# A change to a kernel

A Trainium2 kernel in raw Bass. Each change is traced through the code before it is run; then its result is given, and at the end why.

## The inputs

From the reference program:

~~~python
kernel_name = 'mk_seq_preln_d1_jaxref_r4_f7f46e'
_drawn_inputs = setup_inputs
def setup_inputs(seed: int=0):
    np.random.seed(seed)
    _w = jnp.asarray
    def _L0_attn_setup():
        import jax, jax.numpy as jnp
        import numpy as np
        B, S, D, N = (16, 512, 256, 16)
        key = jax.random.key(seed)
        ks = jax.random.split(key, 8)
        sc = lambda d: 1.0 / np.sqrt(d)
        return {'x': jax.random.normal(ks[0], (B, S, D), jnp.float32), 'WA': jax.random.normal(ks[1], (N, D), jnp.float32) * sc(D), 'WB': jax.random.normal(ks[2], (N, D), jnp.float32) * sc(D), 'WC': jax.random.normal(ks[3], (D, N), jnp.float32) * sc(N), 'WD': jax.random.normal(ks[4], (D, D), jnp.float32) * sc(D), 'bD': jax.random.normal(ks[5], (D,), jnp.float32) * 0.01, 'Wg': jax.random.normal(ks[6], (D, D), jnp.float32) * sc(D), 'bg': jax.random.normal(ks[7], (D,), jnp.float32) * 0.01}
    _L0_attn_in = _L0_attn_setup()
    def _L0_ffn_setup():
        import jax, jax.numpy as jnp
        import numpy as np
        B, S, H = (2, 512, 256)
        E, K, F_EXP, F_SHARED = (16, 2, 128, 256)
        key = jax.random.key(seed)
        ks = jax.random.split(key, 9)
        sc = 1.0 / np.sqrt(H)
        scf = 1.0 / np.sqrt(F_EXP)
        scfs = 1.0 / np.sqrt(F_SHARED)
        return {'x': jax.random.normal(ks[0], (B, S, H), dtype=jnp.float32), 'router_w': jax.random.normal(ks[1], (H, E), dtype=jnp.float32) * sc, 'gate_w': jax.random.normal(ks[2], (E, H, F_EXP), dtype=jnp.float32) * sc, 'up_w': jax.random.normal(ks[3], (E, H, F_EXP), dtype=jnp.float32) * sc, 'down_w': jax.random.normal(ks[4], (E, F_EXP, H), dtype=jnp.float32) * scf, 'shared_gate_w': jax.random.normal(ks[5], (H, F_SHARED), dtype=jnp.float32) * sc, 'shared_up_w': jax.random.normal(ks[6], (H, F_SHARED), dtype=jnp.float32) * sc, 'shared_down_w': jax.random.normal(ks[7], (F_SHARED, H), dtype=jnp.float32) * scfs}
    _L0_ffn_in = _L0_ffn_setup()
    _d = {'L0_attn_x': _L0_attn_in['x'], 'L0_attn_WA': _L0_attn_in['WA'], 'L0_attn_WB': _L0_attn_in['WB'], 'L0_attn_WC': _L0_attn_in['WC'], 'L0_attn_WD': _L0_attn_in['WD'], 'L0_attn_bD': _L0_attn_in['bD'], 'L0_attn_Wg': _L0_attn_in['Wg'], 'L0_attn_bg': _L0_attn_in['bg'], 'L0_ffn_router_w': _L0_ffn_in['router_w'], 'L0_ffn_gate_w': _L0_ffn_in['gate_w'], 'L0_ffn_up_w': _L0_ffn_in['up_w'], 'L0_ffn_down_w': _L0_ffn_in['down_w'], 'L0_ffn_shared_gate_w': _L0_ffn_in['shared_gate_w'], 'L0_ffn_shared_up_w': _L0_ffn_in['shared_up_w'], 'L0_ffn_shared_down_w': _L0_ffn_in['shared_down_w']}
    _x0 = _d['L0_attn_x']
    _d['L0_attn_x'] = jax.random.normal(jax.random.fold_in(jax.random.key(seed), 1), (16, 512, 256), dtype=_x0.dtype)
    del _x0
    return _d
def setup_inputs(seed=0):
    import zlib
    import numpy as np
    out = dict(_drawn_inputs(seed))
    spreads = {}
    factors = {'L0_attn_bD': 7.758, 'L0_attn_bg': 8.0}
    for name, (base, spread) in spreads.items():
        noise = np.random.default_rng([zlib.crc32(name.encode()), seed]).standard_normal(out[name].shape)
        drawn = base * np.exp(spread * noise) if base else spread * noise
        out[name] = jnp.asarray(drawn.astype(out[name].dtype))
    for name, factor in factors.items():
        out[name] = (out[name] * factor).astype(out[name].dtype)
    return out
~~~

## The kernel

This version passes the check below. Parts that the changes do not touch are left out, as marked.

~~~python
from contextlib import ExitStack
import concourse.bass as bass
from concourse import mybir
ALU = mybir.AluOpType
ACT = mybir.ActivationFunctionType
AX_X = mybir.AxisListType.X
F32 = mybir.dt.float32
F32R = mybir.dt.float32r
BF16 = mybir.dt.bfloat16
I32 = mybir.dt.int32
U32 = mybir.dt.uint32
P = 128
EPS = 1e-5
RSQRT_SEED = 1597463007.0
def preln_gated_scan_and_routed_experts(nc, x, wa_t, wb_t, wc_t, wgd_t, bias, router_w, gate_w, up_w, down_w,
                                        shared_gu, shared_down, out):
    B, S, D = x.shape
    N = wa_t.shape[1]
    E = router_w.shape[1]
    F = gate_w.shape[2]
    TOP = 2
    T = B * S
    KC = D // P
    J = S // P
    REGION = T + P
    ROWS = E // 2 * REGION
    HALF = 2 * (-(-(T // P + E - 1) // 8) * 4)
    PAIRS = HALF
    TILES = 2 * PAIRS
    GU = KC * 2 * F
    NOWHERE = 2 ** 30
    W = 16
    SLOTS = 4
    RING = 8
    META0, H2, META1, ROW = D, D + 4, 2 * D + 4, 2 * D + 8
    assert D == KC * P and F == P and D == 2 * F and E == B and E % 2 == 0 and GU == 2 * D and B == 16
    assert HALF <= P and HALF % 8 == 0 and SLOTS * J == 2 * RING
    best_rows = nc.dram_tensor("best_rows", (ROWS, META1), F32, kind="Internal").ap()
# ... lines 39 to 42 left out
    with ExitStack() as ctx:
        def sb(name, shape, dt=F32):
            return ctx.enter_context(nc.sbuf_tensor(name, shape, dt))
        def psum(name, shape, dt=F32):
            return ctx.enter_context(nc.psum_tensor(name, shape, dt))
        def sem(name):
            return ctx.enter_context(nc.semaphore(name))
        ring = sb("ring", [P, SLOTS * J, ROW])
        ident = sb("ident", [P, P])
# ... lines 52 to 55 left out
        ones = sb("ones", [P, P], BF16)
        chosen_sum = sb("chosen_sum", [P, J, TOP, E], BF16)
        slot0 = sb("slot0", [P, 2, J], I32)
        result_row = sb("result_row", [P, J], I32)
        starts = sb("starts", [1, TOP * P], I32)
        weights_at = sb("weights_at", [1, TILES], I32)
        per_expert = sb("per_expert", [P, 4, TOP, E])
        growth = sb("growth", [P, 4, TOP, E])
        grown = sb("grown", [P, 4, TOP, E])
# ... lines 65 to 78 stand in the diff
        xn = sb_a("xn", [P, J, D])
        wab = [sb_a(f"wab{a}", [P, KC, P], F32R) for a in range(2)]
# ... lines 81 to 115 left out
        late = raw_w[:].rearrange("q e w -> q (e w)")
        def staged(b, size, at=0):
# ... lines 118 to 122 left out
        raw_wrt, zeros = staged(5, KC * E), staged(5, S, S)
# ... lines 124 to 132 stand in the diff
        repeated = sb("repeated", [P, TOP * P])
        repeats = sb("repeats", [P, TOP, P], I32)
        target = sb("target", [P, RING, 2], I32)
# ... lines 136 to 140 left out
        misc = psum("misc", [P, 512])
# ... lines 142 to 144 left out
        raw_w_in = sem("raw_w_in")
# ... lines 146 to 155 left out
        raw_down_in = sem("raw_down_in")
        w_hi_ready = sem("w_hi_ready")
        w_lo_ready = sem("w_lo_ready")
        wd_hi_ready = sem("wd_hi_ready")
        wd_lo_ready = sem("wd_lo_ready")
# ... lines 161 to 176 left out
        c_done = sem("c_done")
        c_ready = sem("c_ready")
        xc_ready = sem("xc_ready")
        gated_ready = sem("gated_ready")
        x1_ready = sem("x1_ready")
# ... lines 182 to 195 left out
        slots_ready = sem("slots_ready")
# ... lines 197 to 199 left out
        probs_ready = sem("probs_ready")
# ... lines 201 to 208 left out
        id_ready = sem("id_ready")
        result_row_ready = sem("result_row_ready")
        sent0 = [sem(f"sent0{i}") for i in range(4)]
        sent1 = [sem(f"sent1{i}") for i in range(4)]
        count_done = sem("count_done")
# ... lines 214 to 219 stand in the diff
        bt_done = sem("bt_done")
# ... lines 221 to 238 left out
        def wait_apart(eng, semaphore, value):
            eng.wait_ge(semaphore, value)
            eng.nop(nofuse=True)
        def known(s, least):
            return not isinstance(s, int) or s >= least
# ... lines 244 to 258 left out
        def _(sp):
            def load_x(b, m, n):
                if known(b, SLOTS):
                    wait_apart(sp, xc_ready, 2 * (b - SLOTS) + 2)
                sp.dma_start(xs[:, J * m:J * m + J, :], x_blocks[:, b, :, :]).then_inc(x_in[m], W)
            def load_expert(e):
                gate_up = raw_w[:, bass.ds(e, 1), :].rearrange("q e (c g f) -> q e c g f", c=KC, g=2)[:, 0]
                sp.dma_start(gate_up[:, :, 0, :], gate_w[e].rearrange("(c q) f -> q c f", q=P)).then_inc(raw_w_in, W)
                sp.dma_start(gate_up[:, :, 1, :], up_w[e].rearrange("(c q) f -> q c f", q=P)).then_inc(raw_w_in, W)
                sp.dma_start(raw_down[:, bass.ds(e, 1), :], down_w[e][:, None, :]).then_inc(raw_down_in, W)
# ... lines 269 to 286 left out
            load_x(3, 3, 0)
            def fill(rows, at, end, semaphore):
                regions = rows.rearrange("(g r) d -> r g d", r=REGION)
                nowhere = fill_rows[:, None, at:end].to_broadcast([P, E // 2, end - at])
                sp.dma_start(regions[0:P], nowhere).then_inc(semaphore, W)
                sp.dma_start(regions[REGION - P:REGION], nowhere).then_inc(semaphore, W)
            wait_apart(sp, const_ready, 1)
            fill(second_rows, H2, ROW, filled)
            fill(best_rows, 0, META1, filled)
# ... lines 296 to 307 stand in the diff
                wait_apart(sp, sent0[m], W * J * B // SLOTS)
                if m < SLOTS - 1:
                    wait_apart(sp, sent1[m], W * J * B // SLOTS)
            regs = [sp.alloc_register(f"row_reg{m}") for m in range(8)]
# ... lines 312 to 320 stand in the diff
            def load_sums(q, r, at):
                for h in range(2):
                    sp.dma_start(ring[:, 2 * r + h, 0:D], sums[bass.ds(at[h], P), :]).then_inc(sums_in[r], W)
            for i in range(2):
                at = starts_of(8 * i)
# ... lines 326 to 332 stand in the diff
                    for m in range(4):
                        wait_apart(sp, by_sent[4 * g + m], 2 * W * i)
                        load_best(8 * i + 4 * g + m, 4 * g + m, at[2 * m:2 * m + 2])
            n = HALF // 16
            for g in range(2):
                at = starts_of(P + 8 * g)
                for m in range(4):
                    wait_apart(sp, by_sent[4 * g + m], 2 * W * n)
# ... lines 341 to 355 left out
        def _(pe):
            def transposes(bank, at, src, sem_, n=1):
                for k, s in enumerate(src):
                    last = pe.transpose(bank[:, at + P * k:at + P * k + P], s, ident[:])
                last.then_inc(sem_, n)
            def three_passes(dst, lhs, rhs, depth=KC):
                steps = [(a, b, c) for a, b in PASSES for c in range(depth)]
                for m, (a, b, c) in enumerate(steps):
                    last = pe.matmul(dst, lhs(a, c), rhs(b, c), start=m == 0, stop=m == len(steps) - 1)
# ... lines 365 to 374 left out
            def half(s, m, n):
                f, k = s + 1, s
                front, back, tail = has_front(s), has_back(s), known(s, 1)
                last = isinstance(s, int) and s == B
                last_back = isinstance(s, int) and s == B - 1
# ... lines 380 to 392 left out
                def projected(bank, at, g):
                    two = bank[:].rearrange("q (j d) -> q j d", j=2)
                    pe.matmul(two, ones[:], bias_parts[:, None, at:at + D].to_broadcast([P, 2, D]), start=True, stop=False)
                    for h in range(2):
                        rows = slice((2 * g + h) * P, (2 * g + h + 1) * P)
                        for a, b in PASSES:
                            for c in range(KC):
                                end = pe.matmul(two[:, h], xT[a][:, c, rows], wgd[b][:, c, at:at + D], start=False,
                                                stop=at == 0 and h == 1 and (a, b, c) == (1, 0, KC - 1))
                    return end
                def recurrent(g):
# ... lines 404 to 412 left out
                    for onto, start in ((zv[1], False), (c_bank[g], True)):
                        for h in range(2):
                            at = (2 * g + h) * P
                            end = pe.matmul(onto[:, h * D:(h + 1) * D], state_parts[0:96, at:at + P], wc_parts[0:96, :],
                                            start=start, stop=start or h == 1)
                    end.then_inc(c_done, 1)
                def ranks_of(b):
# ... lines 420 to 425 left out
                    for j in range(J):
                        last = pe.matmul(ranks, ones[:], chosen_sum[:, j:j + 1].to_broadcast([P, J, TOP, E]),
# ... lines 428 to 451 left out
                if front:
# ... lines 453 to 458 left out
                    three_passes(misc[:], lambda a, c: wab[a][:, c, :], lambda b, c: xT[b][:, c, :]).then_inc(ab_done, 1)
# ... lines 460 to 462 left out
                if tail and not last:
# ... lines 464 to 466 left out
                if front:
# ... lines 468 to 473 stand in the diff
                if back:
# ... lines 475 to 479 left out
                if back:
                    pe.wait_ge(h2T_ready, 2 * k + 2)
                    if tail:
# ... lines 483 to 487 left out
                    for j in range(J):
                        for a in range(2):
                            for c in range(KC):
                                end = pe.matmul(misc[:, j * 2 * E:(j + 1) * 2 * E], h2T[a][:, c, j * P:(j + 1) * P],
# ... lines 492 to 508 left out
                if last_back:
                    pe.wait_ge(sum_ready, B)
                    pe.wait_ge(rank_out, B)
                    for j in range(J):
                        end = pe.matmul(misc[:, 0:TOP * E], ones[:], chosen_sum[:, j].rearrange("q k e -> q (k e)"),
                                        start=j == 0, stop=j == J - 1)
                    end.then_inc(count_done, 1)
                if back:
                    shared_up(1)
            pe.wait_ge(const_ready, 1)
# ... lines 519 to 529 stand in the diff
                                 start=True, stop=True)
            last.then_inc(count_done, 1)
            gate_up_w = [w.rearrange("q e w -> q (e w)") for w in (w_hi[:], w_lo[:])]
            down_parts = [w.rearrange("q e d -> q (e d)") for w in (wd_hi[:], wd_lo[:])]
            btr, bgu, bth, bdn = (tr[0], tr[1]), (zv[0], zv[1]), (cb, misc), (gu, dn)
            regs = [pe.alloc_register(f"weight_reg{k}") for k in range(12)]
            def rows_transposed(q, r, n):
                p = r % 2
                pe.wait_ge(rows_in[r], 2 * W * (n + 1))
# ... lines 539 to 542 left out
            def gate_up(q, p, at):
# ... lines 544 to 546 left out
                for h in range(2):
                    last = three_passes(bgu[p][:, h * 2 * F:(h + 1) * 2 * F],
# ... lines 549 to 556 left out
            def down(q, p, at):
# ... lines 558 to 560 left out
                for h in range(2):
                    last = three_passes(bdn[p][:, h * D:(h + 1) * D], lambda a, c: b_innerT[a][:, p, h * P:(h + 1) * P],
                                        lambda b, c: down_parts[b][:, bass.ds(at[h], D)], depth=1)
                last.then_inc(bdn_done, 1)
            def eight_pairs(i, last=False):
                for g in range(2):
# ... lines 567 to 569 left out
                    pe.load(use, weights_at[0:1, bass.ds(16 * i + 8 * g - behind, 8 + behind)])
                    at = [pe.snap(w, min_val=0, max_val=(E - 1) * D) for w in use]
                    for m in range(4):
# ... lines 573 to 575 left out
                        if not (last and r == 7):
                            rows_transposed(q + 1, (r + 1) % 8, i + (r == 7))
# ... lines 578 to 585 stand in the diff
                return at
            pe.wait_ge(tab_ready, 2)
            rows_transposed(0, 0, 0)
            eight_pairs(0)
            with pe.Fori(1, PAIRS // 8 - 1) as i:
                eight_pairs(i)
            at = eight_pairs(PAIRS // 8 - 1, last=True)
# ... lines 593 to 596 left out
        def _(act):
# ... lines 598 to 600 left out
            def turned_out(dst, bank, g, done):
                act.activation(dst[:, :, g * 2 * P:(g + 1) * 2 * P].rearrange("q c (h t) -> q h c t", h=2),
                               bank[:].rearrange("q (h c t) -> q h c t", h=2, c=KC), ACT.Copy).then_inc(done, 1)
            def inner_hi(k, c):
# ... lines 605 to 607 left out
                act.activation(innerT[0][:, c, :], act_s[:, c, :], ACT.Copy).then_inc(innerT_hi, 1)
            def half(s, m, n):
                f, k = s + 1, s
# ... lines 611 to 630 stand in the diff
                        act.wait_ge(x1_ready, 2 * f + g)
                    act.activation(gate_t[:], zv[0][:].rearrange("q (j d) -> q j d", j=2), ACT.Tanh,
                                   scale=0.5).then_inc(gate_ready, 1)
                def c_out(g):
                    act.wait_ge(c_done, 2 * f + g + 1)
                    if known(f, 1) or g:
                        act.wait_ge(x1_ready, 2 * f + g)
                    act.activation(x_c[:], c_bank[g][:].rearrange("q (j d) -> q j d", j=2), ACT.Copy).then_inc(c_ready, 1)
# ... lines 639 to 643 left out
                def h2(j):
                    row = ring[:, J * m + j, :]
                    normalise(row[:, H2:META1], row[:, 0:D], j, h2_ready)
                def states_out(q):
                    act.activation(state_parts[q:q + N, :], states[:], ACT.Copy).then_inc(states_hi, 1)
# ... lines 649 to 651 left out
                if front:
                    act.wait_ge(ab_done, f + 1)
                    if known(f, 1):
# ... lines 655 to 667 stand in the diff
                    if known(f, 1):
                        act.wait_ge(c_done, 2 * f)
# ... lines 670 to 686 left out
                if back:
                    if known(k, 1):
                        act.wait_ge(up_done, 2 * k)
# ... lines 690 to 696 stand in the diff
                if back:
                    silu_out(0)
                if xn_next:
                    act.wait_ge(c_done, 2 * f + 2)
# ... lines 701 to 703 left out
                if back:
                    act.wait_ge(below_ready, 2 * k + 2)
                    if known(k, 1):
                        act.wait_ge(probs_ready, k)
# ... lines 708 to 714 stand in the diff
            wgd_in = raw_wgd.rearrange("q (c n) -> q c n", c=KC)
            act.activation(wgd[0][:, :, 0:D], wgd_in[:, :, 0:D], ACT.Copy).then_inc(attn_hi, 1)
            act.activation(wgd[0][:, :, D:2 * D], wgd_in[:, :, D:2 * D], ACT.Copy, scale=-1.0).then_inc(attn_hi, 1)
            act.activation(wc_hi, raw_wc, ACT.Copy).then_inc(attn_hi, 1)
            act.activation(wc_parts[0:64, :], raw_wc[0:64, :], ACT.Copy).then_inc(attn_hi, 1)
            act.activation(state_parts[:], zeros, ACT.Copy).then_inc(attn_hi, 1)
# ... lines 721 to 763 left out
        def _(dve):
# ... lines 765 to 801 left out
            table_steps = (
# ... lines 803 to 814 left out
                lambda: dve.tensor_tensor(off, tile_no[:].to_broadcast([P, TOP]), tiles_before, ALU.subtract),
                lambda: dve.tensor_tensor(limit, limit, room[:, :, 0], ALU.add),
                lambda: dve.scalar_tensor_tensor(over, off, float(P), limit, ALU.mult, ALU.subtract),
                lambda: dve.scalar_tensor_tensor(off, off, float(P), limit, ALU.mult, ALU.min),
                lambda: dve.scalar_tensor_tensor(off, way, 1.0, off, ALU.add, ALU.mult),
                lambda: dve.tensor_scalar(table_cols[:, 2:4], expert, float(E - 1), float(D), ALU.min, ALU.mult),
                lambda: dve.tensor_tensor(table_cols[:, 0:2], off, first, ALU.add),
                lambda: dve.tensor_scalar(past, expert, float(E), float(P), ALU.is_ge, ALU.mult),
# ... lines 823 to 836 stand in the diff
                                         bank[:].rearrange("q (h c t) -> q h c t", h=2, c=KC),
                                         dst[0][:, :, at].rearrange("q c (h t) -> q h c t", h=2).bitcast(F32), ALU.subtract)
            def half(s, m, n):
                f, k, p = s + 1, s, m % 2
                mf, nf, mt = (m + 1) % 4, n + (m == 3), (m + 3) % 4
                front, back, tail = has_front(s), has_back(s), known(s, 1)
                last = isinstance(s, int) and s == B
                last_back = isinstance(s, int) and s == B - 1
# ... lines 845 to 890 left out
                def count(b):
# ... lines 892 to 907 left out
                def odds_of(b):
                    dve.wait_ge(prob_step, 5 * b + 2)
                    dve.scalar_tensor_tensor(odds[:], under[:], 1.0, odds[:], ALU.add, ALU.mult).then_inc(prob_step, 1)
                def odds_total(b):
                    dve.wait_ge(prob_step, 5 * b + 3)
                    dve.tensor_reduce(odds_sum[:], odds[:, :, 0:E], AX_X, ALU.add).then_inc(prob_step, 1)
                def best_weight(b, r):
                    dve.wait_ge(prob_step, 5 * b + 4)
                    dve.reciprocal(ring[:, J * r:J * r + J, META0 + 1], odds_sum[:]).then_inc(prob_step, 1)
# ... lines 917 to 936 stand in the diff
                    for i in range(NEWTON):
# ... lines 938 to 943 stand in the diff
                    newton_op(s + 2, p, 9)
                if front:
                    dve.wait_ge(decay_ready, f + 1)
                    dve.tensor_tensor_scan(states[:], states[:], misc[32:32 + N, :], 0.0,
# ... lines 948 to 954 stand in the diff
                if front:
# ... lines 956 to 974 stand in the diff
                    places_from_base(k - 1)
                    places_chosen(k - 1)
                if front:
# ... lines 978 to 993 stand in the diff
                        turned_rest(h2T, tr[g], g).then_inc(h2T_ready, 1)
                if front:
                    y_stats(0)
                    y_stats(1)
                    y_means(0)
# ... lines 999 to 1006 stand in the diff
                    dve.tensor_reduce(logits[:], both, AX_X, ALU.add).then_inc(logits_ready, 1)
# ... lines 1008 to 1029 left out
                if back:
# ... lines 1031 to 1033 left out
                    dve.tensor_tensor(chosen[:], expert_of_col[:, None, None, :].to_broadcast([P, J, TOP, E]),
                                      best_at[:, :, 0:TOP][:, :, :, None].to_broadcast([P, J, TOP, E]),
                                      ALU.is_equal).then_inc(chosen_ready, 1)
                if front:
                    if back:
                        dve.wait_ge(h2_ready, J * k + J)
                    if xn_next:
                        dve.wait_ge(xn_ready, J * (s + 3))
# ... lines 1042 to 1050 stand in the diff
                    dve.wait_ge(xT_hi, 2 * (s + 2) + 1)
                    turned_rest(xT, tr[0], 0).then_inc(xT_ready, 1)
# ... lines 1053 to 1065 left out
                if last_back:
                    places(k)
                    count(k)
# ... lines 1069 to 1077 stand in the diff
                    ln1_stats(b, b, 0, j)
                for j in range(J):
# ... lines 1080 to 1103 left out
            dve.tensor_tensor(wab[1][:], raw_wab.rearrange("q (c n) -> q c n", c=KC), wab[0][:].bitcast(F32),
                              ALU.subtract).then_inc(attn_lo, 1)
            wgd_in = raw_wgd.rearrange("q (c n) -> q c n", c=KC)
            dve.tensor_tensor(wgd[1][:, :, 0:D], wgd_in[:, :, 0:D], wgd[0][:, :, 0:D].bitcast(F32),
                              ALU.subtract).then_inc(attn_lo, 1)
            dve.scalar_tensor_tensor(wgd[1][:, :, D:2 * D], wgd_in[:, :, D:2 * D], -1.0, wgd[0][:, :, D:2 * D].bitcast(F32),
                                     ALU.mult, ALU.subtract).then_inc(attn_lo, 1)
            dve.tensor_tensor(wc_parts[64:96, :], raw_wc[64:96, :], wc_hi[64:96, :].bitcast(F32),
                              ALU.subtract).then_inc(attn_lo, 1)
            for g in range(2):
                dve.wait_ge(xT_hi, g + 1)
                turned_rest(xT, tr[g], g).then_inc(xT_ready, 1)
# ... lines 1116 to 1126 stand in the diff
                dve.tensor_tensor(bx[1][:, p, :], tr[p][:], bx[0][:, p, :].bitcast(F32), ALU.subtract).then_inc(bx_lo, 1)
            def inner_rest(q, p):
                dve.wait_ge(bh_hi, q + 1)
                dve.tensor_tensor(b_innerT[1][:, p, :], (cb, misc)[p][:, 0:2 * F], b_innerT[0][:, p, :].bitcast(F32),
                                  ALU.subtract).then_inc(bh_ready, 1)
            def results_out(q, r, n, second):
                dve.wait_ge(bdn_done, q + 1)
# ... lines 1134 to 1140 stand in the diff
                    ins = dve.scalar_tensor_tensor(y[:, r, h, :], (gu, dn)[r % 2][:, h * D:(h + 1) * D], row[:, at:at + 1],
                                                   row[:, 0:D], ALU.mult, ALU.add)
                ins.then_inc(by_ready, 1)
            def pair(q, r, n, second, last=False):
                p = r % 2
                if not last:
# ... lines 1147 to 1153 left out
                dve.tensor_tensor(b_inner[:, p, :].rearrange("q (h f) -> q h f", h=2), gu_bank(p)[:, :, F:2 * F],
# ... lines 1155 to 1161 stand in the diff
            dve.tensor_tensor(repeated[:], repeated[:], zv[0][:, 0:TOP * P], ALU.is_lt).then_inc(repeat_step, 1)
# ... lines 1163 to 1183 left out
        def _(pool):
# ... lines 1185 to 1226 left out
            def half(s, m, n):
                f, k = s + 1, s
                mf, mt = (m + 1) % 4, (m + 3) % 4
                front, back, tail = has_front(s), has_back(s), known(s, 1)
                last = isinstance(s, int) and s == B
                def x_plus_c(g):
                    wait_apart(pool, c_ready, 2 * f + g + 1)
                    pool.tensor_tensor(x_c[:], xs[:, J * mf + 2 * g:J * mf + 2 * g + 2, :], x_c[:],
                                       ALU.add).then_inc(xc_ready, 1)
                def inner_lo(b, c):
                    wait_apart(pool, innerT_hi, 2 * b + c + 1)
                    pool.tensor_tensor(innerT[1][:, c, :], act_s[:, c, :], innerT[0][:, c, :].bitcast(F32),
                                       ALU.subtract).then_inc(innerT_ready, 1)
                def send_second(j):
                    pool.indirect_dma_start(
# ... lines 1242 to 1257 stand in the diff
                if tail:
                    wait_apart(pool, slots_ready, 2 * k)
                    wait_apart(pool, probs_ready, k)
                    wait_apart(pool, id_ready, k)
# ... lines 1262 to 1281 stand in the diff
                    if known(k, 1):
                        wait_apart(pool, result_row_ready, k)
                    pool.tensor_copy(ring[:, J * m:J * m + J, META1].bitcast(I32), result_row[:]).then_inc(id_ready, 1)
                    wait_apart(pool, id_ready, k + 1)
                    pool.tensor_scalar(result_row[:], result_row[:], S, None, ALU.add).then_inc(result_row_ready, 1)
                    wait_apart(pool, under_ready, k + 1)
                    if known(k, 1):
                        wait_apart(pool, probs_ready, k)
# ... lines 1290 to 1349 left out
~~~

## The check

Each version is built for the chip and then run in the instruction-level simulator with its race detector on. The run must end, and the outputs must be finite and agree with the reference within bounds. A version can fail by a data race, a semaphore race, a deadlock, NaN or inf, wrong values, a read of memory that it has not written, or a refusal by the build. The simulator fills memory that was never written with NaN and refuses most reads of bytes that still belong to an earlier tile.

## Change 1, to the kernel above

~~~diff
--- before.py
+++ after.py
@@ -65,14 +65,13 @@
         room = sb("room", [P, TOP, E + 1])
         of_tile = sb("of_tile", [P, 8, TOP])
         table_cols = sb("table_cols", [P, 8])
-        bx = [sb(f"bx{a}", [P, 2, 2 * KC * P], F32R) for a in range(2)]
-        b_innerT = [sb(f"b_innerT{a}", [P, 2, 2 * P], F32R) for a in range(2)]
         wd_hi = sb("wd_hi", [P, E, D], F32R)
         part_a = ctx.enter_context(ExitStack())
         def sb_a(name, shape, dt=F32):
             return part_a.enter_context(nc.sbuf_tensor(name, shape, dt))
         raw_w = sb_a("raw_w", [P, E, GU])
         raw_down = sb_a("raw_down", [P, E, D])
+        w_hi_early = sb_a("w_hi_early", [P, E // 2, GU], F32R)
         xs = sb_a("xs", [P, SLOTS * J, D])
         wgd = [sb_a(f"wgd{a}", [P, KC, 2 * D], F32R) for a in range(2)]
         xT = [sb_a(f"xT{a}", [P, KC, S], F32R) for a in range(2)]
@@ -124,9 +123,12 @@
         wc_hi = h2T[0][:, 0, 0:D]
         place_i = act_s[:, 0, 0:2 * J * TOP * E].bitcast(I32).rearrange("q (a w e) -> q a w e", a=2, e=E)
         growth_i = act_s[:, 1, 0:2 * TOP * E].bitcast(I32).rearrange("q (a k e) -> q a k e", a=2, k=TOP)
+        assert E // 2 * GU == SLOTS * J * D
         w_lo = sb("w_lo", [P, E, GU], F32R)
         wd_lo = sb("wd_lo", [P, E, D], F32R)
         w_hi = sb("w_hi", [P, E, GU], F32R)
+        bx = [sb(f"bx{a}", [P, 2, 2 * KC * P], F32R) for a in range(2)]
+        b_innerT = [sb(f"b_innerT{a}", [P, 2, 2 * P], F32R) for a in range(2)]
         y = sb("y", [P, RING, 2, D])
         b_silu = sb("b_silu", [P, 2, 2 * F])
         b_inner = sb("b_inner", [P, 2, 2 * F])
@@ -214,6 +216,7 @@
         tab_step = sem("tab_step")
         tab_ready = sem("tab_ready")
         filled = sem("filled")
+        last_sums_sent = sem("last_sums_sent")
         sums_filled = sem("sums_filled")
         rows_in = [sem(f"rows_in{i}") for i in range(8)]
         sums_in = [sem(f"sums_in{i}") for i in range(8)]
@@ -296,12 +299,13 @@
             wait_apart(sp, attn_lo, 4)
             wait_apart(sp, ffn_lo, 3)
             wait_apart(sp, bias_ready, 3)
-            with sp.Fori(1, B // 4) as i:
+            with sp.Fori(1, 3) as i:
                 for m in range(4):
                     load_x(4 * i + m, m, i)
-                    load_expert(4 * i + m - 4)
-            for e in range(B - 4, B):
-                load_expert(e)
+                    load_expert(8 * i + 2 * m - 8)
+                    load_expert(8 * i + 2 * m - 7)
+            for m in range(4):
+                load_x(B - 4 + m, m, B // 4 - 1)
             fill(sums, 0, D, sums_filled)
             wait_apart(sp, tab_ready, 2)
             for m in range(SLOTS):
@@ -312,9 +316,10 @@
             def starts_of(first):
                 sp.load(regs, starts[0:1, bass.ds(first, 8)])
                 return [sp.snap(r, min_val=0, max_val=ROWS - P) for r in regs]
-            def load_best(q, r, at):
+            def load_best(q, r, at, start=0, end=META1):
                 for h in range(2):
-                    sp.dma_start(ring[:, 2 * r + h, 0:META1], best_rows[bass.ds(at[h], P), :]).then_inc(rows_in[r], W)
+                    sp.dma_start(ring[:, 2 * r + h, start:end], best_rows[bass.ds(at[h], P), start:end]).then_inc(
+                        rows_in[r] if end == META1 else sums_in[r], W)
             def load_second(q, r, at):
                 for h in range(2):
                     sp.dma_start(ring[:, 2 * r + h, H2:ROW], second_rows[bass.ds(at[h], P), :]).then_inc(rows_in[r], W)
@@ -326,7 +331,12 @@
                 for m in range(4):
                     if 4 * i + m == RING - RING // SLOTS:
                         wait_apart(sp, sent1[SLOTS - 1], W * J * B // SLOTS)
-                    load_best(4 * i + m, 4 * i + m, at[2 * m:2 * m + 2])
+                    load_best(4 * i + m, 4 * i + m, at[2 * m:2 * m + 2], start=META0)
+            wait_apart(sp, last_sums_sent, W * J)
+            for i in range(2):
+                at = starts_of(8 * i)
+                for m in range(4):
+                    load_best(4 * i + m, 4 * i + m, at[2 * m:2 * m + 2], end=META0)
             with sp.Fori(1, HALF // 16) as i:
                 for g in range(2):
                     at = starts_of(16 * i + 8 * g)
@@ -468,6 +478,12 @@
                     pe.wait_ge(states_ready, f + 1)
                     pe.wait_ge(states_hi, 2 * f + 2)
                     recurrent(0)
+                if last:
+                    pe.wait_ge(tab_step, 18)
+                    for c in range(4):
+                        end = pe.matmul(misc[0:1, c * P:(c + 1) * P], table_cols[:, c:c + 1], ident[:],
+                                        start=True, stop=True)
+                    end.then_inc(count_done, 1)
                 if tail:
                     for j in range(J):
                         shared_down_of(k - 1, j)
@@ -519,11 +535,6 @@
             front_transposes(0, 0)
             front_transposes(0, 1)
             half_steps(pe, half)
-            pe.wait_ge(tab_step, 18)
-            for c in range(4):
-                last = pe.matmul(misc[0:1, c * P:(c + 1) * P], table_cols[:, c:c + 1], ident[:],
-                                 start=True, stop=True)
-            last.then_inc(count_done, 1)
             pe.wait_ge(tab_step, 22)
             for c in range(4, 8):
                 last = pe.matmul(zv[0][:, (c - 4) * P:(c - 3) * P], table_cols[:, c:c + 1].to_broadcast([P, P]), ident[:],
@@ -578,8 +589,8 @@
                         if known(q, 1):
                             inner_turned(q - 1, (m + 1) % 2)
                         if first and m == 0:
-                            pe.wait_ge(w_lo_ready, E // 2)
-                            pe.wait_ge(wd_lo_ready, E // 4)
+                            pe.wait_ge(w_lo_ready, E // 2 + E // 4)
+                            pe.wait_ge(wd_lo_ready, E // 2 + E // 8)
                         gate_up(q, m % 2, at[here:here + 2])
                         if known(q, 2):
                             down(q - 2, m % 2, at[here - 4:here - 2])
@@ -611,20 +622,26 @@
                 front, back, tail = has_front(s), has_back(s), known(s, 1)
                 last_back = isinstance(s, int) and s == B - 1
                 xn_next = not isinstance(s, int) or s + 2 < B
-                pairs_split = 0
-                def expert_hi(count):
-                    nonlocal pairs_split
-                    if last_back:
-                        for e in range(pairs_split, pairs_split + count):
-                            act.activation(w_hi[:, 2 * e:2 * e + 2, :], raw_w[:, 2 * e:2 * e + 2, :], ACT.Copy).then_inc(
-                                w_hi_ready, 1)
-                        pairs_split += count
+                def expert_hi():
+                    if not known(s, 4) or isinstance(s, int) and s >= B:
+                        return
+                    if not isinstance(s, int):
+                        act.wait_ge(raw_w_in, 2 * W * (s - 3))
+                        act.activation(w_hi_early[:, bass.ds(s - 4, 1), :], raw_w[:, bass.ds(s - 4, 1), :], ACT.Copy).then_inc(
+                            w_hi_ready, 1)
+                        act.wait_ge(raw_down_in, W * (s - 3))
+                        act.activation(wd_hi[:, bass.ds(s - 4, 1), :], raw_down[:, bass.ds(s - 4, 1), :], ACT.Copy).then_inc(
+                            wd_hi_ready, 1)
+                    else:
+                        e = E // 2 + 2 * (s - B + 4)
+                        act.wait_ge(raw_w_in, 2 * W * E)
+                        act.wait_ge(xc_ready, 2 * s + 2)
+                        act.activation(w_hi[:, e:e + 2, :], raw_w[:, e:e + 2, :], ACT.Copy).then_inc(w_hi_ready, 1)
                 def down_hi():
-                    if isinstance(s, int) and B - 3 <= s < B - 1:
-                        if s == B - 3:
-                            act.wait_ge(raw_down_in, W * E)
-                        for e in range((s - B + 3) * E // 2, (s - B + 4) * E // 2, 4):
-                            act.activation(wd_hi[:, e:e + 4, :], raw_down[:, e:e + 4, :], ACT.Copy).then_inc(wd_hi_ready, 1)
+                    if isinstance(s, int) and B - 4 <= s < B - 2:
+                        e = E // 2 + 4 * (s - B + 4)
+                        act.wait_ge(raw_down_in, W * E)
+                        act.activation(wd_hi[:, e:e + 4, :], raw_down[:, e:e + 4, :], ACT.Copy).then_inc(wd_hi_ready, 1)
                 def gates_out(g):
                     act.wait_ge(z_done, 2 * f + g + 1)
                     if known(f, 1) or g:
@@ -655,13 +672,10 @@
                         act.wait_ge(states_ready, f)
                         act.wait_ge(states_hi, 2 * f)
                     act.activation(states[:], misc[0:N, :], ACT.Tanh).then_inc(decay_ready, 1)
+                if not last_back:
+                    expert_hi()
                 if tail:
                     inner_hi(k - 1, 1)
-                if last_back:
-                    act.wait_ge(raw_w_in, 2 * W * E)
-                    act.wait_ge(c_done, 2 * B)
-                    act.wait_ge(x1_ready, 2 * B)
-                expert_hi(2)
                 if front:
                     gates_out(0)
                     act.wait_ge(scanned, f + 1)
@@ -690,7 +704,8 @@
                     for g in range(2):
                         act.wait_ge(t2_done, 2 * k + g + 1)
                         turned_out(h2T[0], tr[g], g, h2T_hi)
-                expert_hi(4)
+                if last_back:
+                    expert_hi()
                 if front:
                     c_out(1)
                 down_hi()
@@ -708,7 +723,6 @@
                     act.activation(under[:], below[:], ACT.Tanh, scale=0.5).then_inc(under_ready, 1)
                     inner_hi(k, 0)
                     silu_out(1)
-                expert_hi(2)
             act.wait_ge(attn_w_in, W * 9)
             act.wait_ge(stage_zeroed, 4)
             act.activation(wab[0][:], raw_wab.rearrange("q (c n) -> q c n", c=KC), ACT.Copy).then_inc(attn_hi, 1)
@@ -823,14 +837,19 @@
                 lambda: dve.scalar_tensor_tensor(over, over, 0.0, past, ALU.max, ALU.add),
                 lambda: dve.tensor_scalar(table_cols[:, 6:8], way, 1.0, None, ALU.add),
                 lambda: dve.scalar_tensor_tensor(table_cols[:, 4:6], way, (P - 1) / 2, over, ALU.mult, ALU.add))
-            def steps_to_table(s, at, end):
-                if isinstance(s, int) and s == B:
-                    for m in range(at, end):
-                        if m == 0:
-                            dve.wait_ge(count_done, 1)
-                        else:
-                            dve.wait_ge(tab_step, m)
-                        table_steps[m]().then_inc(tab_step, 1)
+            def steps_to_table(at, end):
+                for m in range(at, end):
+                    if m == 0:
+                        dve.wait_ge(count_done, 1)
+                    else:
+                        dve.wait_ge(tab_step, m)
+                    table_steps[m]().then_inc(tab_step, 1)
+            def tables_out():
+                dve.wait_ge(count_done, 2)
+                rows_of = misc[0:1, :].rearrange("q (a k t) -> q a k t", a=2, k=TOP)
+                dve.tensor_copy(starts[:], misc[0:1, 0:TOP * P]).then_inc(tab_ready, 1)
+                dve.tensor_copy(weights_at[:].rearrange("q (k t) -> q k t", k=TOP),
+                                rows_of[:, 1, :, 0:HALF]).then_inc(tab_ready, 1)
             def turned_rest(dst, bank, g):
                 at = slice(g * 2 * P, (g + 1) * 2 * P)
                 return dve.tensor_tensor(dst[1][:, :, at].rearrange("q c (h t) -> q h c t", h=2),
@@ -917,20 +936,27 @@
                 def next_newton(i):
                     if front:
                         newton_op(s + 3, 1 - p, i)
-                def expert_lo(count):
-                    nonlocal pairs_split
-                    for e in range(pairs_split, pairs_split + count):
-                        dve.wait_ge(w_hi_ready, e + 1)
-                        dve.tensor_tensor(w_lo[:, 2 * e:2 * e + 2, :], raw_w[:, 2 * e:2 * e + 2, :],
-                                          w_hi[:, 2 * e:2 * e + 2, :].bitcast(F32), ALU.subtract).then_inc(w_lo_ready, 1)
-                    pairs_split += count
+                def expert_lo():
+                    if not known(s, 4) or isinstance(s, int) and s >= B:
+                        return
+                    if not isinstance(s, int):
+                        dve.wait_ge(w_hi_ready, s - 3)
+                        dve.tensor_tensor(w_lo[:, bass.ds(s - 4, 1), :], raw_w[:, bass.ds(s - 4, 1), :],
+                                          w_hi_early[:, bass.ds(s - 4, 1), :].bitcast(F32), ALU.subtract).then_inc(w_lo_ready, 1)
+                        dve.wait_ge(wd_hi_ready, s - 3)
+                        dve.tensor_tensor(wd_lo[:, bass.ds(s - 4, 1), :], raw_down[:, bass.ds(s - 4, 1), :],
+                                          wd_hi[:, bass.ds(s - 4, 1), :].bitcast(F32), ALU.subtract).then_inc(wd_lo_ready, 1)
+                    else:
+                        e = E // 2 + 2 * (s - B + 4)
+                        dve.wait_ge(w_hi_ready, s - 3)
+                        dve.tensor_tensor(w_lo[:, e:e + 2, :], raw_w[:, e:e + 2, :], w_hi[:, e:e + 2, :].bitcast(F32),
+                                          ALU.subtract).then_inc(w_lo_ready, 1)
                 def down_lo():
-                    if isinstance(s, int) and B - 3 <= s < B - 1:
-                        for e in range((s - B + 3) * E // 2, (s - B + 4) * E // 2, 4):
-                            dve.wait_ge(wd_hi_ready, e // 4 + 1)
-                            dve.tensor_tensor(wd_lo[:, e:e + 4, :], raw_down[:, e:e + 4, :], wd_hi[:, e:e + 4, :].bitcast(F32),
-                                              ALU.subtract).then_inc(wd_lo_ready, 1)
-                pairs_split = 0
+                    if isinstance(s, int) and B - 4 <= s < B - 2:
+                        e = E // 2 + 4 * (s - B + 4)
+                        dve.wait_ge(wd_hi_ready, s - 3)
+                        dve.tensor_tensor(wd_lo[:, e:e + 4, :], raw_down[:, e:e + 4, :], wd_hi[:, e:e + 4, :].bitcast(F32),
+                                          ALU.subtract).then_inc(wd_lo_ready, 1)
                 if isinstance(s, int) and s == -1:
                     dve.wait_ge(ln1_moments, 2 * J)
                     dve.wait_ge(xn_ready, J)
@@ -938,6 +964,8 @@
                         newton_op(1, 1, i)
                 if back:
                     newton_op(s + 2, p, 8)
+                if last:
+                    tables_out()
                 if tail:
                     gated_inner(k - 1, 1)
                 if back:
@@ -948,7 +976,7 @@
                                            ALU.mult, ALU.add).then_inc(scanned, 1)
                 if back:
                     newton_op(s + 2, p, 10)
-                if tail:
+                if tail and not last:
                     odds_of(k - 1)
                 if back:
                     newton_op(s + 2, p, 11)
@@ -956,19 +984,20 @@
                     dve.wait_ge(states_hi, 2 * f + 1)
                     dve.tensor_tensor(state_parts[32:32 + N, :], states[:], state_parts[0:N, :].bitcast(F32),
                                       ALU.subtract).then_inc(states_ready, 1)
-                if tail:
+                if tail and not last:
                     odds_total(k - 1)
                 stats(0)
                 stats(1)
-                if tail:
+                if tail and not last:
                     best_weight(k - 1, mt)
-                steps_to_table(s, 0, 18)
                 stats(2)
                 stats(3)
                 means(0)
                 means(1)
                 means(2)
                 means(3)
+                if not last_back:
+                    expert_lo()
                 if tail and not last:
                     places(k - 1)
                     count(k - 1)
@@ -978,16 +1007,12 @@
                     y_gated(0)
                 if tail and not last:
                     slots(k - 1, mt)
-                if last_back:
-                    expert_lo(2)
                 if tail:
                     add_shared(0)
                 if front:
                     y_sum(0)
                 if tail:
                     add_shared(1)
-                if last_back:
-                    expert_lo(1)
                 if back:
                     for g in range(2):
                         dve.wait_ge(h2T_hi, 2 * k + g + 1)
@@ -999,8 +1024,7 @@
                     y_means(1)
                 if front:
                     y_gated(1)
-                if last_back:
-                    expert_lo(1)
+                down_lo()
                 if back:
                     dve.wait_ge(router_done, k + 1)
                     both = misc[:, 0:J * 2 * E].rearrange("q (j a e) -> q j e a", a=2, e=E)
@@ -1042,9 +1066,6 @@
                     if stats_next:
                         dve.wait_ge(ln1_moments, J * (s + 3) + J)
                     dve.wait_ge(ln2_moments, J * f + J)
-                down_lo()
-                if last_back:
-                    expert_lo(1)
                 next_newton(0)
                 next_newton(1)
                 if xn_next:
@@ -1069,9 +1090,10 @@
                     places_from_base(k)
                     places_chosen(k)
                     slots(k, m)
-                    expert_lo(2)
-                if last:
-                    steps_to_table(s, 18, 22)
+                    odds_of(k)
+                    odds_total(k)
+                    best_weight(k, m)
+                    steps_to_table(0, 22)
             wait_apart(dve, moments_set, 1)
             def first_stats(b):
                 for j in range(J):
@@ -1116,11 +1138,7 @@
             first_stats(1)
             dve.wait_ge(const_ready, 1)
             half_steps(dve, half)
-            dve.wait_ge(count_done, 2)
-            rows_of = misc[0:1, :].rearrange("q (a k t) -> q a k t", a=2, k=TOP)
-            dve.tensor_copy(starts[:], misc[0:1, 0:TOP * P]).then_inc(tab_ready, 1)
-            dve.tensor_copy(weights_at[:].rearrange("q (k t) -> q k t", k=TOP), rows_of[:, 1, :, 0:HALF]).then_inc(tab_ready, 1)
-            dve.wait_ge(w_hi_ready, E // 2)
+            dve.wait_ge(w_hi_ready, E // 2 + E // 4)
             dve.tensor_tensor(w_lo[:, E - 2:E, :], raw_w[:, E - 2:E, :], w_hi[:, E - 2:E, :].bitcast(F32),
                               ALU.subtract).then_inc(w_lo_ready, 1)
             def rows_rest(p):
@@ -1134,7 +1152,9 @@
                 if known(n, 1):
                     dve.wait_ge(by_sent[r], 2 * W * n)
                 if second:
-                    dve.wait_ge(sums_in[r], 2 * W * (n - HALF // 16 + 1))
+                    dve.wait_ge(sums_in[r], 2 * W * (n - HALF // 16 + 2))
+                elif isinstance(n, int) and n == 0:
+                    dve.wait_ge(sums_in[r], 2 * W)
                 at = (META1 if second else META0) + 1
                 for h in range(2):
                     row = ring[:, 2 * r + h, :]
@@ -1155,7 +1175,7 @@
                                   b_silu[:, p, :].rearrange("q (h f) -> q h f", h=2), ALU.mult).then_inc(binner, 1)
                 if known(q, 2):
                     results_out(q - 2, (r + 6) % 8, n if r >= 2 else n - 1, second)
-            dve.wait_ge(w_lo_ready, E // 2)
+            dve.wait_ge(w_lo_ready, E // 2 + E // 4)
             dve.wait_ge(count_done, 3)
             dve.tensor_scalar(repeated[:], zv[0][:, TOP * P:2 * TOP * P], tile_no[:], None, ALU.mult).then_inc(repeat_step, 1)
             dve.wait_ge(repeat_step, 1)
@@ -1242,16 +1262,25 @@
                         out=second_rows, out_offset=bass.IndirectOffsetOnAxis(
                             ap=ring[:, J * mt + j, META0:META0 + 1].bitcast(I32), axis=0),
                         in_=ring[:, J * mt + j, H2:ROW], in_offset=None).then_inc(sent1[mt], W)
-                def send_best(j):
+                def send_best(j, start=0, end=META1):
                     pool.indirect_dma_start(
                         out=best_rows, out_offset=bass.IndirectOffsetOnAxis(ap=slot0[:, mt % 2, j:j + 1], axis=0),
-                        in_=ring[:, J * mt + j, 0:META1], in_offset=None).then_inc(sent0[mt], W)
+                        in_=ring[:, J * mt + j, start:end], in_offset=None, element_offset=start).then_inc(
+                            sent0[mt] if end == META1 else last_sums_sent, W)
                 def second_weight(b, r):
                     wait_apart(pool, prob_step, 5 * b + 5)
                     pool.tensor_tensor(ring[:, J * r:J * r + J, META1 + 1], odds[:, :, E],
                                        ring[:, J * r:J * r + J, META0 + 1], ALU.mult).then_inc(probs_ready, 1)
+                if last:
+                    second_weight(k - 1, mt)
+                    wait_apart(pool, slots_ready, 2 * k)
+                    wait_apart(pool, id_ready, k)
+                    wait_apart(pool, probs_ready, k)
+                    for j in range(J):
+                        send_best(j, start=META0)
                 if tail:
                     inner_lo(k - 1, 1)
+                if tail and not last:
                     second_weight(k - 1, mt)
                 if front:
                     x_plus_c(0)
@@ -1262,20 +1291,18 @@
                     wait_apart(pool, h2_ready, J * k)
                     if isinstance(s, int) and s == 1:
                         wait_apart(pool, filled, 4 * W)
-                    for j in range(2 if last else J):
+                    for j in range(J):
                         send_second(j)
                 if front:
                     x_plus_c(1)
                 if tail:
+                    sums_of_last = {"end": META0} if last else {}
                     wait_apart(pool, shared_added, 2 * k - 1)
-                    send_best(0)
-                    send_best(1)
+                    send_best(0, **sums_of_last)
+                    send_best(1, **sums_of_last)
                     wait_apart(pool, shared_added, 2 * k)
-                    send_best(2)
-                    send_best(3)
-                if last:
-                    send_second(2)
-                    send_second(3)
+                    send_best(2, **sums_of_last)
+                    send_best(3, **sums_of_last)
                 if back:
                     if known(k, SLOTS):
                         wait_apart(pool, sent1[m], W * J * n)
~~~

### Trace

1. The hunks, in order.
 - Allocation: `bx`, `b_innerT` (12288 bytes) move behind `w_hi`. `w_hi_early` (16384 bytes) joins part_a before `xs`.
 - New semaphore `last_sums_sent`.
 - SP: the expert loop becomes `Fori(1, 3)` with two experts per x block. `load_x` 12..15 follow it.
 - SP: `load_best` gains column bounds. The first eight pairs of tiles load in two parts, on `rows_in` and `sums_in`.
 - PE: the table matmuls into `misc` move into the last half. The weight thresholds become 12 and 10.
 - ACT and DVE: `expert_hi`, `expert_lo`, `down_hi` and `down_lo` are spread over halves 4..15.
 - DVE: table steps move to half 15, `tables_out` to half 16. `odds_of`, `odds_total` and `best_weight` of the last block move to half 15.
 - DVE: `results_out` gets new `sums_in` thresholds.
 - Pool: the last block's best rows go out as metadata, then sums.

2. Overlays. Offsets from part_a's start: `raw_w` 0..32768, `raw_down` ..49152, `w_hi_early` ..65536, `xs` ..81920, `wgd` ..90112, `xT` ..98304. The second set, if it starts at the same place (the closing line is left out): `w_lo` 0..32768, `wd_lo` ..49152, `w_hi` ..81920, `bx` ..90112, `b_innerT` ..94208, `y` ..110592. So `w_hi[0:8]` has the bytes of `w_hi_early`, and `w_hi[8:16]` those of `xs`; the new assert (4096 == 4096) fits that. The low parts lie in place over the raw weights, each written after a `w_hi_ready` or `wd_hi_ready` wait. `bx` lies on `wgd` and is filled from PE transposes, which follow PE's last read of `wgd` in PE order. Later neighbours of `y` and `b_silu` stand on left-out lines, and the space total cannot be formed.

3. Is `xs` free when ACT writes `w_hi[:, e:e + 2]`? For s = 12, e = 8, which is `xs` slot 0 holding block 12. `act.wait_ge(xc_ready, 2 * s + 2)` is 26, and block 12's second `x_plus_c` makes the 26th increment. For s = 15, e = 14, slot 3, value 32, block 15. This is the criterion `load_x` uses to reuse a slot, so the writes are ordered.

4. Counts. With the symbolic halves being 4..11, `w_hi_ready` gets 8, then 4 from s = 12..15: 12. DVE's s = 12 waits for 9, s = 14 for 11, and the trailing instruction for 12. `w_lo_ready` gets 8 + 3 + 1 = 12, as PE awaits. `wd_hi_ready` and `wd_lo_ready` get 8 + 2 = 10, as awaited. Loads: i = 1 brings experts 0..7 and i = 2 brings 8..15.

5. Which increments meet `act.wait_ge(raw_w_in, 2 * W * (s - 3))`? At s = 4 the value is 32, meant as expert 0's gate and up transfers. After `load_x(4, ...)`, SP issues gate 0, up 0, down 0, gate 1, up 1, down 1 with no wait between experts 0 and 1. All four gate and up transfers add 16 to the one `raw_w_in`. Gate 0 and gate 1 together make 32 while up 0 is outstanding. Individual engine shares can mix too.

6. Does the SP queue order them? The Trainium skill's page on DMA says completion is not FIFO per issuing engine, and that two DMAs in flight sharing one semaphore let a wait for the earlier pass on the later one's increments. The gates on `xc_ready` hold back an issue, not a completion, and SP never waits on `raw_w_in`. By half 4 up to experts 8 and 9 may have been issued, so many sets of increments can reach 32. A middle trip, s = 8, asks for 160 under the same condition.

7. The same holds for `act.wait_ge(raw_down_in, W * (s - 3))`: at s = 4 the value is 16, and expert 1's down transfer can supply it. The removed code awaited `2 * W * E` and `W * E`, full totals that only all the transfers together can meet. The integer halves keep such totals. The eight partial waits in the symbolic halves are where the guarantee is lost. On failure ACT reads `raw_w` or `raw_down` while a transfer is writing it.

8. Table moves. `steps_to_table(0, 22)` starts on `count_done` 1, made in half 15. PE's `tab_step` 18 wait therefore needs only DVE half 15, and `tables_out` waits for `count_done` 2 from PE in half 16. Steps 18..21 do not wait for that. The PE copy of `table_cols` into `misc` follows DVE's reading of the counts through `tab_step`. No cycle appears.

9. Split rows. Metadata transfers put 64 on `sent0[3]`, leaving its total intact, and sums put 64 on `last_sums_sent`, which SP awaits in full. The columns are disjoint, and `element_offset=start` places them. Pool has waited for slots, ids and probabilities before the metadata sends.

10. Are all first-trip sums awaited by DVE? HALF is 80, so HALF // 16 is 5. The second pass at n = 5 awaits 4W, one extra pair, which agrees with the new load. The first pass uses `elif isinstance(n, int) and n == 0`. But `pair` calls `results_out(q - 2, (r + 6) % 8, n if r >= 2 else n - 1, second)`. Slots 6 and 7 of trip 0 are consumed by r = 0 and 1 of trip 1.

11. If trip 1 is a loop trip, as in the printed PE and SP loops, n - 1 is symbolic. The `isinstance` test is then false, and `row[:, 0:D]` of slots 6 and 7 is read with no wait on `sums_in[6]` or `sums_in[7]`. `rows_in` now covers only columns from META0. That could be a data race late in the run. DVE's own loop is left out, so this stays a conditional second finding.

12. Weighing. The first fault met is in half 4: partial counts on `raw_w_in` and `raw_down_in`, met by interchangeable increments of unordered transfers on every trip from 4 to 11. It rests on printed lines. The unawaited sums of slots 6 and 7 come after it and depend on unseen loop peeling. The forecast is a semaphore race on `raw_w_in`, with a data race as the alternative report.

Verdict before the run: it fails with a semaphore race (chance of passing: 22 in 100).

### Result

The version read memory that it had not written, or went out of bounds.

~~~text
RuntimeError: Attempt to read data for sbuf tensor w_hi (id: 76) accessed memory that's potentially conflicting with
  - w_hi_early (line 71, 
~~~

## Trying a fix

The message, cut after "(line 71,", refuses a read through `w_hi` of bytes last claimed by `w_hi_early`. In the loop halves 4 to 11 ACT writes the high parts of experts 0 to 7 through `w_hi_early`, and DVE reads them by that name. By step 2's offsets those are the bytes of `w_hi[0:8]`, 49152 to 65536. Nothing rewrites them as `w_hi`: the integer halves write only from expert `E // 2` up. The likely reader is PE's `gate_up`, which takes every expert through `gate_up_w`, built from `w_hi[:]`. Equal addresses do not transfer ownership. A repair must write those parts under the name PE reads. PE picks the expert by register, so it cannot choose between two tensors; the writer and its DVE reader should change. The allocation of `w_hi_early` stays, since it keeps the bytes apart from `xs`. `wd_hi` and `w_lo` already use one name each.

~~~diff
--- before.py
+++ after.py
@@ -628,5 +628,5 @@
                     if not isinstance(s, int):
                         act.wait_ge(raw_w_in, 2 * W * (s - 3))
-                        act.activation(w_hi_early[:, bass.ds(s - 4, 1), :], raw_w[:, bass.ds(s - 4, 1), :], ACT.Copy).then_inc(
+                        act.activation(w_hi[:, bass.ds(s - 4, 1), :], raw_w[:, bass.ds(s - 4, 1), :], ACT.Copy).then_inc(
                             w_hi_ready, 1)
                         act.wait_ge(raw_down_in, W * (s - 3))
@@ -943,5 +943,5 @@
                         dve.wait_ge(w_hi_ready, s - 3)
                         dve.tensor_tensor(w_lo[:, bass.ds(s - 4, 1), :], raw_w[:, bass.ds(s - 4, 1), :],
-                                          w_hi_early[:, bass.ds(s - 4, 1), :].bitcast(F32), ALU.subtract).then_inc(w_lo_ready, 1)
+                                          w_hi[:, bass.ds(s - 4, 1), :].bitcast(F32), ALU.subtract).then_inc(w_lo_ready, 1)
                         dve.wait_ge(wd_hi_ready, s - 3)
                         dve.tensor_tensor(wd_lo[:, bass.ds(s - 4, 1), :], raw_down[:, bass.ds(s - 4, 1), :],
~~~

The writes of experts 0 to 7, their subtraction and PE's reads now all name `w_hi`, so the ownership refusal should go. Addresses, counts and space are unchanged, and `w_hi_early` still reserves the bytes. The risk lies in a fault that this one may hide: the unawaited sums of slots 6 and 7 from step 11. It could show as a race, which makes success about even. Chance of passing: 50 in 100.

The patched version passed the check.

The pass confirms that the name under which experts 0 to 7 were written was what the check refused. By the offsets of step 2 the addresses and bytes stay as they were, so the patch only quiets the check; the patched version was not run on a chip. Those offsets assume that the second set starts where part_a does, on a line left out; the message itself shows only that the two tensors share bytes that were read. It gives up no overlap and no order, and keeps `w_hi_early` as an unwritten placeholder. The waits of steps 5 to 7 are unchanged.

## Why change 1 failed

The rule that decides the case is printed in the check: the simulator refuses most reads of bytes that still belong to an earlier tile, and a shared address does not pass them on. Before the change, `expert_hi` wrote the pairs of experts from 0 upward under the name that PE reads, so the rule was kept.

With equal addresses the stored bytes are the same before and after, so the repair satisfies the checker's ownership rule and changes no data. By the code's arithmetic a chip would read the right values here, so only the checker objects (not run on a chip).

The trace in hindsight. Step 2 went wrong. It stated that "`w_hi[0:8]` has the bytes of `w_hi_early`" and treated equal bytes as enough. Listing the writers by name would have shown the gap: steps 3 and 4 already had the four integer halves starting at e = 8, and the check's text prints the refusal rule.

Step 12 ranked a possible semaphore race first, above a refusal that no schedule avoids. The partial waits of steps 5 to 7, such as `act.wait_ge(raw_w_in, 2 * W * (s - 3))`, remain in the patched version, and the simulator accepted them. The Trainium skill's page on DMA says that two transfers in flight sharing a semaphore can meet such a wait early, so the count alone does not show that the expert's data has landed. Steps 5 to 7 and 12 went too far in taking a weak count for a fault, because an earlier wait may already show that the counted transfers have landed. The same page says that each engine's semaphore increment lands only after that engine's earlier writes. SP issues x blocks 5 to 8 behind experts 0 to 7, two experts before each block. If those loads use the same 16 engines and ACT's work in halves 4 to 11 follows waits for their full counts on `x_in`, the experts have landed. Those waits and the layout of `x_blocks` stand on left-out lines, so whether a chip is at risk here is not shown.

The lines behind the conditional `sums_in` finding of steps 10 and 11 are also unchanged in the patched version, and the race detector reported nothing there. DVE's loop is left out, so whether the finding's condition holds is not shown. The counts of step 4 hold.

To carry over. When a change writes bytes through a new tensor overlaid on another, list the writers of each range under the name the reader uses. In this simulator equal addresses do not make such a read legal.
